# A change to a kernel

A Trainium2 kernel in Tile. Each change is traced through the code before it is run; then its result is given, and at the end why.

## The inputs

From the reference program:

~~~python
kernel_name = 'mk_gnn_ffn_d1_gnn_r8_61fc6c'
~~~

The reference program's inputs, by name, type and shape:

~~~text
x: float32 [384, 1024]
src: int32 [12288]
dst: int32 [12288]
edge_type_5: int32 [12288]
L0_gnn_edge_type_weights: float32 [4]
L0_gnn_wq: float32 [1024, 1024]
L0_gnn_bq: float32 [1024]
L0_gnn_wk: float32 [1024, 1024]
L0_gnn_bk: float32 [1024]
L0_gnn_wv: float32 [1024, 1024]
L0_gnn_bv: float32 [1024]
L0_gnn_wiq: float32 [1024, 1024]
L0_gnn_biq: float32 [1024]
L0_gnn_wik: float32 [1024, 1024]
L0_gnn_bik: float32 [1024]
L0_gnn_wiv: float32 [1024, 1024]
L0_gnn_biv: float32 [1024]
L0_gnn_wo: float32 [1024, 1024]
L0_gnn_bo: float32 [1024]
L0_ffn_w1_w: float32 [512, 1024]
L0_ffn_w1_s: float32 [512]
L0_ffn_w2_w: float32 [512, 1024]
L0_ffn_w2_s: float32 [512]
L0_ffn_h1_w: float32 [512, 512]
L0_ffn_h1_s: float32 [512]
L0_ffn_h2_w: float32 [512, 512]
L0_ffn_h2_s: float32 [512]
L0_ffn_w3_w: float32 [1024, 512]
L0_ffn_w3_s: float32 [1024]
~~~

## The kernel

This version passes the check below. Parts that the changes do not touch are left out, as marked.

~~~python
# ... lines 1 to 4 stand in the diff
from concourse.masks import make_identity
from concourse._compat import with_exitstack
FP = mybir.dt.float32
FR = mybir.dt.float32r
BF = mybir.dt.bfloat16
HF = mybir.dt.float16
I32 = mybir.dt.int32
U16 = mybir.dt.uint16
AF = mybir.ActivationFunctionType
ALU = mybir.AluOpType
N = 384
F = 1024
FH = 512
E = 12288
H = 16
D = 64
P = 128
NT = N // P
KF = F // P
KH = FH // P
NCOL = E // P
# ... lines 26 to 33 stand in the diff
FAR = 1e30
BQ, BK, BV, BIQ, BIK, W1S, W2S, H1S, H2S = 0, 8, 16, 24, 32, 40, 44, 48, 52
NVEC = 56
@with_exitstack
def gnn_ffn_kernel(ctx: ExitStack, tc: tile.TileContext, x, edges, etw, vecs, rows,
                   wq, wiq, wk, wik, wv, wiv, wo, w1, w2, h1, h2, w3, out):
    nc = tc.nc
    const = ctx.enter_context(tc.tile_pool(name="const", bufs=1))
    wpool = ctx.enter_context(tc.tile_pool(name="weights", bufs=4))
    act = ctx.enter_context(tc.tile_pool(name="act", bufs=1))
    stage = ctx.enter_context(tc.tile_pool(name="stage", bufs=2))
    small = ctx.enter_context(tc.tile_pool(name="small", bufs=4))
    ps_mm = ctx.enter_context(tc.tile_pool(name="ps_mm", bufs=2, space=bass.MemoryType.PSUM))
    engines = mybir.EngineType
    order = ctx.enter_context(ExitStack())
    order.enter_context(tc.manual_schedule(
        engines={engines.SP, engines.Activation, engines.DVE, engines.PE}))
    xs = act.tile([P, NT, F], FP, name="xs")
    for queue, c in ((nc.sync, slice(0, FH)), (nc.scalar, slice(FH, F))):
        queue.dma_start(xs[:, 0, c], x[:P, c])
    for t in (1, 2):
        nc.sync.dma_start(xs[:, t, :], x[t * P:(t + 1) * P, :])
    ed = const.tile([P, 3, NCOL], I32, name="ed")
    nc.scalar.dma_start(ed, edges)
    wt = const.tile([P, 4], FP, name="wt")
    vec = const.tile([P, NVEC], FP, name="vec")
    row = const.tile([P, 2, F], FP, name="row")
    def load_small():
        nc.sync.dma_start(vec, vecs)
        nc.sync.dma_start(wt, bass.AP(tensor=etw.tensor, offset=etw.offset, ap=[[0, P], [1, 4]]))
    biv = const.tile([P, KF], FP, name="biv")
    def load_rows():
        nc.sync.dma_start(row, bass.AP(tensor=rows.tensor, offset=rows.offset + F,
                                       ap=[[0, P], [F, 2], [1, F]]))
# ... lines 68 to 80 stand in the diff
                    v[:, :, a:b], src[:, c0 + a:c0 + b].rearrange("(k p) n -> p k n", p=P)))
                if a == 0 and between:
                    between()
            views.append(v)
            at += k * n
        return views
    ident = const.tile([P, P], FP, name="ident")
    make_identity(nc, ident)
    eps = const.tile([P, 1], FP, name="eps")
# ... lines 90 to 98 stand in the diff
        if st is None:
            st = small.tile([P, 2, 6], FP, name="st")
            for i in range(2):
                statistics(t, st, i)
        mv = small.tile([P, 2], FP, name="mv")
        nc.vector.bn_aggr(mv, st.rearrange("p a b -> p (a b)"))
        sd = small.tile([P, 1], FP, name="sd")
        nc.scalar.activation(sd, mv[:, 1:2], AF.Sqrt, bias=eps, scale=1.0)
        rs = small.tile([P, 1], FP, name="rs")
        nc.vector.reciprocal(rs, sd)
        mr = small.tile([P, 1], FP, name="mr")
        nc.vector.scalar_tensor_tensor(mr, mv[:, 0:1], -1.0, rs, op0=ALU.mult, op1=ALU.mult)
        return mv, rs, mr
    def layernorm(t, xn, st=None):
        mv, rs, mr = moments(t, st)
        nc.vector.tensor_scalar(xn[:, :FH], xs[:, t, :FH], mv[:, 0:1], rs,
                                op0=ALU.subtract, op1=ALU.mult)
        nc.scalar.activation(xn[:, FH:], xs[:, t, FH:], AF.Identity, bias=mr, scale=rs)
    def matmul_T(w, src, o):
        nk = w.shape[1]
        ps = ps_mm.tile([P, 512], FP, tag="mm", name="ps")
        for k in range(nk):
            nc.tensor.matmul(ps[:, :N], lhsT=w[:, k, o * P:(o + 1) * P], rhs=src[:, k, :],
                             start=(k == 0), stop=(k == nk - 1))
        return ps[:, :N]
    def matmul_R(w, src, t):
        nk = w.shape[1]
        ps = ps_mm.tile([P, 512], FP, tag="mm", name="ps")
        for k in range(nk):
            nc.tensor.matmul(ps[:, :w.shape[2]], lhsT=src[:, k, t * P:(t + 1) * P], rhs=w[:, k, :],
                             start=(k == 0), stop=(k == nk - 1))
        return ps[:, :w.shape[2]]
    halves = lambda name, w: [(f"{name}{i}", [(w, i * FH, (i + 1) * FH)]) for i in range(2)]
    plan = (halves("wq", wq) + halves("wiq", wiq) + halves("wv", wv) + halves("wiv", wiv)
            + halves("wk", wk) + halves("wik", wik) + halves("wo", wo))
    ffn = [("w1", [(w1, 0, FH)]), ("w2", [(w2, 0, FH)]),
           ("h12", [(h1, 0, FH), (h2, 0, FH)]), ("w3", [(w3, 0, F)])]
    early = []
# ... lines 137 to 143 stand in the diff
    lows = const.tile([P, len(pieces)], FP, name="lows")
    def inspect(raws):
        for raw in raws:
            at = lows.shape[1] - len(pieces)
            w, i = pieces.pop(0)
            nc.sync.dma_start(raw, bass.AP(tensor=w.tensor, offset=w.offset + i * P * F,
                                           ap=[[F, P], [1, F]]))
            low = raw.bitcast(U16).rearrange("p (f two) -> p f two", two=2)[:, :, 0]
            nc.scalar.activation(junk, low, AF.Copy, accum_out=lows[:, at:at + 1])
    q2T = act.tile([P, KF, N], FP, name="q2T")
    xT = act.tile([P, KF, N], FP, tag="xT", name="xT")
    with tc.tile_pool(name="edge", bufs=1) as ep, tc.tile_pool(name="krow", bufs=2) as krp, \
# ... lines 156 to 164 stand in the diff
        spare = ep.tile([P, CHUNK], FP, name="spare")
        nc.gpsimd.iota(spare, pattern=[[P, CHUNK]], base=CELLS, channel_multiplier=1,
                       allow_small_or_imprecise_dtypes=True)
        later = jp.bitcast(FP)
        bare = ep.tile([P, NT, N], FP, name="bare")
        edf = ep.tile([P, 2, NCOL], FP, name="edf")
        key = ep.tile([P, NCOL], FP, name="key")
        keyr = ep.tile([NCOL, P], FP, name="keyr")
        sp = ep.tile([P, 4, 4], FP, name="sp")
        sts = [small.tile([P, 2, 6], FP, name="st") for _ in range(NT)]
        mvs, sds, rss, mrs, xn = {}, {}, {}, {}, {}
        wide, narrow = slice(0, FH), slice(FH, F)
# ... lines 177 to 180 left out
        def deviation(t):
            mvs[t] = small.tile([P, 2], FP, name="mv")
            nc.vector.bn_aggr(mvs[t], sts[t].rearrange("p a b -> p (a b)"))
            sds[t] = small.tile([P, 1], FP, name="sd")
            nc.scalar.activation(sds[t], mvs[t][:, 1:2], AF.Sqrt, bias=eps, scale=1.0)
        def scales(t):
            rss[t] = small.tile([P, 1], FP, name="rs")
            nc.vector.reciprocal(rss[t], sds[t])
            mrs[t] = small.tile([P, 1], FP, name="mr")
            nc.vector.scalar_tensor_tensor(mrs[t], mvs[t][:, 0:1], -1.0, rss[t],
                                           op0=ALU.mult, op1=ALU.mult)
            xn[t] = stage.tile([P, F], FP, tag="stage", name="xn")
        def normal(t):
            nc.vector.tensor_scalar(xn[t][:, wide], xs[:, t, wide], mvs[t][:, 0:1], rss[t],
                                    op0=ALU.subtract, op1=ALU.mult)
            nc.scalar.activation(xn[t][:, narrow], xs[:, t, narrow], AF.Identity, bias=mrs[t],
                                 scale=rss[t])
        pts = {}
        def turned(t):
            for g in range(2):
                pts[t, g] = ps_up.tile([P, 4, P], FP, tag="up", name="pt")
                for i in range(4):
                    k = 4 * g + i
                    nc.tensor.transpose(pts[t, g][:, i, :], xn[t][:, k * P:(k + 1) * P], ident)
        def evicted(t, g, copy):
            copy(xT[:, 4 * g:4 * g + 4, t * P:(t + 1) * P], pts.pop((t, g)))
        with tc.tile_pool(name="ps_up", bufs=5, space=bass.MemoryType.PSUM) as ps_up:
# ... lines 208 to 218 left out
            evicted(0, 0, nc.scalar.copy)
# ... lines 220 to 222 left out
            evicted(0, 1, nc.scalar.copy)
# ... lines 224 to 229 left out
            evicted(1, 0, nc.scalar.copy)
            nc.vector.scalar_tensor_tensor(key, edf[:, 0, :], float(N), edf[:, 1, :],
                                           op0=ALU.mult, op1=ALU.add)
            turned(2)
            kt = ps_mm.tile([P, 512], FP, tag="mm", name="kt")
            nc.tensor.transpose(kt[:NCOL, :P], key, ident)
            evicted(1, 1, nc.scalar.copy)
            evicted(2, 0, nc.vector.tensor_copy)
            evicted(2, 1, nc.scalar.copy)
            nc.vector.tensor_copy(keyr, kt[:NCOL, :P])
            nc.sync.dma_start(keyd, keyr)
        nc.vector.scalar_tensor_tensor(sp[:, 0, :], wt, -1.0, wt, op0=ALU.mult, op1=ALU.max)
# ... lines 242 to 251 stand in the diff
        val = ep.tile([P, NCOL], FP, name="val")
        def values():
            ty = ep.tile([P, NCOL], I32, name="ty")
            nc.vector.tensor_scalar(ty, ed[:, 2, :], 3.0, None, op0=ALU.add)
            ty3 = ep.tile([P, NCOL], I32, name="ty3")
# ... lines 257 to 263 stand in the diff
        def keys(c0):
            n = min(CHUNK + DEEP - 1, NCOL - c0)
            kr = krp.tile([P, CHUNK + DEEP - 1, P], FP, tag="kr", name="kr")
            src = keyd[c0:c0 + n, :]
            nc.sync.dma_start(kr[:, :n, :], bass.AP(tensor=src.tensor, offset=src.offset,
                                                    ap=[[0, P], [P, n], [1, P]]))
            return kr.rearrange("p c j -> p (c j)")
        def flight(c):
            return DEEP if c // 16 in DENSE else DEEP - 1
        def targets(c0, krf):
            for j in range(CHUNK):
# ... lines 275 to 277 left out
                nc.vector.scalar_tensor_tensor(jk[:, :w], krf[:, j * P:j * P + w], key[:, c:c + 1],
                                               later[:, :w], op0=ALU.is_equal, op1=ALU.mult,
                                               accum_out=cnt[:, c:c + 1])
            s = slice(c0, c0 + CHUNK)
            lost = krp.tile([P, CHUNK], FP, tag="lost", name="lost")
            nc.vector.scalar_tensor_tensor(lost, cnt[:, s], 0.0, spare, op0=ALU.is_gt, op1=ALU.mult)
            nc.vector.tensor_tensor(cell[:, s], key[:, s], lost, op=ALU.max)
        sent = []
        def after(ins, earlier):
            tc.add_manual_dep(ins, earlier.name, mybir.DependencyInfo(
                mybir.DependencyClass.Sync, mybir.DependencyReason.DATA), reason="table")
        def scatter(c0):
            for c in range(c0, c0 + CHUNK):
                i = nc.gpsimd.indirect_dma_start(
                    out=tab, in_=val[:, c:c + 1], in_offset=None,
                    out_offset=bass.IndirectOffsetOnAxis(ap=cell[:, c:c + 1], axis=0)).ins
                for other in sent[max(c - flight(c) + 1, 0):]:
                    tc.declare_no_dep(i, other, reason="no cell in common")
# ... lines 296 to 302 stand in the diff
            c0 = next(asked, None)
            if c0 is not None:
                krs.append(keys(c0))
        def chunk(more=True):
            c0 = len(sent)
            targets(c0, krs.pop(0))
            if c0 == 0:
                values()
            scatter(c0)
            if more:
                ask()
        ask()
        ask()
        nc.sync.dma_start(cells, bare)
        def project(src, name, bias):
            dst = act.tile([P, KF, N], FP, tag="t", name=name, bufs=2)
            for half in range(2):
                (w,) = queue.pop(0)
                for i in range(4):
                    o = 4 * half + i
                    ps = matmul_T(w, src, i)
                    nc.scalar.activation(dst[:, o, :], ps, AF.Identity, bias=bias[:, o:o + 1])
                prefetch()
            return dst
        def minus(to, a, b):
            nc.vector.tensor_tensor(to, a, b, op=ALU.subtract)
        def quarters(src, n):
            return [src[:, k:k + HK, r:r + n] for r in (0, n) for k in (0, HK)]
        def row_sums(src, n, **place):
            sums = act.tile([P, 4, HK, n], FP, name="sums", **place)
            s1, s2, s3, s4 = (sums[:, i] for i in range(4))
            a11, a12, a21, a22 = quarters(src, n)
            minus(s3, a11, a21)
            nc.vector.tensor_add(s1, a21, a22)
            minus(s2, s1, a11)
            minus(s4, a12, s2)
            return s1, s2, s3, s4
        def blocks(at=0):
            left, right = queue[at][0], queue[at + 1][0]
# ... lines 342 to 353 stand in the diff
                for k in range(HK):
                    nc.tensor.matmul(ps[o // 2][:, o % 2, :HN], lhsT=w[:, k, o * P:(o + 1) * P],
# ... lines 356 to 362 stand in the diff
            c11, c12, c21, c22 = (dst[:, o:o + HK, r:r + HN] for r, o in
                                  ((0, 0), (0, HK), (HN, 0), (HN, HK)))
            def plus(to, ps, more):
                for p in range(2):
                    o = slice(2 * p, 2 * p + 2)
                    nc.vector.tensor_add(to[:, o, :], ps[p], more[:, o, :])
            def finish(to, ps, more, column):
                for o in range(4):
                    nc.vector.scalar_tensor_tensor(
                        to[:, o, :], ps[o // 2][:, o % 2, :], bias[:, column + o:column + o + 1],
                        more[:, o, :], op0=ALU.add, op1=ALU.add)
            m1 = product(b11, a11)
# ... lines 375 to 383 stand in the diff
            m2 = product(b21, a12)
            beside[2]()
            finish(c11, m2, c11, 0)
            minus(b21, b21, b11)
            m5 = product(b12, s1)
            plus(c12, m5, c12)
            finish(c22, m5, c21, HK)
            beside[3]()
            finish(c12, product(b22, s4), c12, HK)
            finish(c21, product(b21, a22), c21, 0)
            for _ in range(2):
                queue.pop(0)
                prefetch()
# ... lines 397 to 404 stand in the diff
            ask()
            chunk(False)
            prefetch()
            ask()
            sums_x = row_sums(xT, HN, tag="k2T")
# ... lines 410 to 425 stand in the diff
            def product_R(steps):
                ps = ps_st.tile([P, 512], FP, tag="st", name="ps")
                for i, (x, w) in enumerate(steps):
                    nc.tensor.matmul(ps, lhsT=x, rhs=w, start=i == 0, stop=i == len(steps) - 1)
                return ps
            def block(x, w):
                return product_R([(x[:, k, :], w[:, k, :]) for k in range(HK)])
            def last_tile(half):
# ... lines 434 to 449 stand in the diff
            add(c21, m7, c12)
            add(c11, m2, c11)
            minus(b21, b21, b11)
# ... lines 453 to 470 stand in the diff
    k2T = act.tile([P, KF, N], FP, tag="k2T", name="k2T")
    ps_ff = ctx.enter_context(tc.tile_pool(name="ps_ff", bufs=4, space=bass.MemoryType.PSUM))
    late = ctx.enter_context(tc.tile_pool(name="late", bufs=1))
# ... lines 474 to 484 stand in the diff
            inspect([raw[:, i, :] for i in range(NT)])
        inspect([stage.tile([P, F], FP, tag="stage", name="raw") for _ in range(n)])
    with tc.tile_pool(name="attn", bufs=1) as ap, \
            tc.tile_pool(name="ps_pt", bufs=2, space=bass.MemoryType.PSUM) as ps_pt:
# ... lines 489 to 506 stand in the diff
            for j in range(2):
                sc = bank("sc")
                r = slice(j * D, (j + 1) * D)
                nc.tensor.matmul(sc[:, :N], lhsT=q2T[r, pair, t * P:(t + 1) * P],
                                 rhs=k2T[r, pair, :], start=True, stop=True)
                out.append(sc)
            return out
        def exponentials(u, scs):
            t = u % NT
            es[u] = []
            dens[u] = small.tile([P, 2], FP, name="den")
# ... lines 518 to 524 stand in the diff
                es[u].append(e)
        def normalised(u):
            rd = small.tile([P, 2], FP, name="rd")
            nc.vector.reciprocal(rd, dens.pop(u))
            for j, e in enumerate(es[u]):
                nc.vector.tensor_scalar(e, e, rd[:, j:j + 1], None, op0=ALU.mult)
        def transposed(u):
            pair, t = divmod(u, NT)
            out = []
            for j, e in enumerate(es.pop(u)):
                pt = ps_pt.tile([P, NT, P], FP, tag="pt", name="pp")
                for m in range(NT):
                    nc.tensor.transpose(pt[:, m, :], e[:, m * P:(m + 1) * P], ident)
                out.append((pTs[pair % 2][:, j * NT:(j + 1) * NT, t * P:(t + 1) * P], pt))
            return out
        def weighted(pair):
            av = ps_mm.tile([P, 512], FP, tag="mm", name="av")
            for m in range(NT):
                for j in range(2):
                    h = 2 * pair + j
                    nc.tensor.matmul(av[j * D:(j + 1) * D, :N], lhsT=v2[:, m, h * D:(h + 1) * D],
                                     rhs=pTs[pair % 2][:, j * NT + m, :],
                                     start=(m == 0), stop=(m == NT - 1))
            nc.scalar.activation(aT[:, pair, :], av[:, :N], AF.Identity,
                                 bias=biv[:, pair:pair + 1])
        units = H // 2 * NT
# ... lines 551 to 561 stand in the diff
            for u, sc in zip(new, scs):
                exponentials(u, sc)
            if s >= 2 and max(slots[s - 2]) >= NT * pairs + NT - 1:
                weighted(pairs)
                pairs += 1
            for i in range(2):
                if i < len(old):
                    pt = transposed(old[i])
                    nc.vector.tensor_copy(*pt[0])
                    nc.scalar.copy(*pt[1])
# ... lines 572 to 600 stand in the diff
    def remainder(lo, full, hi):
        nc.vector.tensor_tensor(lo, full, hi.bitcast(FP), op=ALU.subtract)
    def transpose_x2(t):
        for g in range(2):
            pt = ps_out.tile([P, 4, P], FP, tag="out", name="pt")
            for i in range(4):
                k = 4 * g + i
                nc.tensor.transpose(pt[:, i, :], xn[:, t, k * P:(k + 1) * P], ident)
# ... lines 609 to 646 stand in the diff
            for n, (w, x, k) in enumerate(todo):
                nc.tensor.matmul(ps[:, rows], lhsT=w[:, k, o * P:(o + 1) * P], rhs=x[:, k, rows],
                                 start=n == 0, stop=n == len(todo) - 1)
        def products(w, src):
            return [(w, src[i], k) for i in parts for k in range(w.shape[1])]
        def accumulate(groups, nk):
            for k in range(nk):
                for ps, operands in groups:
                    for i in parts:
                        l, r = operands(i, k)
                        nc.tensor.matmul(ps, lhsT=l, rhs=r, start=(i, k) == (0, 0),
                                         stop=(i, k) == (len(parts) - 1, nk - 1))
        taken = []
        def bank():
            taken.append(len(taken) % 3)
            if taken[-1] == 2:
                return ps_mm.tile([P, 512], FP, tag="mm", name="ps")
            return ps_ff.tile([P, 512], FP, tag="ff", name="ps")
        if not fast:
            plan.extend(ffn)
            for _ in ffn:
                prefetch()
            (w1s,), (w2s,), h12, (w3s,) = [queue.pop(0) for _ in ffn]
            transpose_x2(NT - 1)
            x2T = [act.tile([P, KF, N], FP, tag="xT", name="x2T")]
            nc.vector.tensor_add(x2T[0], x2[0].bitcast(FP), x2[1].bitcast(FP))
        else:
            (w1s,), (w2s,) = early
            h12, (w3s,) = [load_w(*p, rounded=True) for p in ffn[2:]]
            x2T = x2
        def hidden():
            a = act.tile([P, KF, N], FR if fast else FP, tag="t", name="g", bufs=2)
            return [a[:, i * KH:(i + 1) * KH, :] for i in parts]
# ... lines 680 to 682 left out
        if fast:
            two, one = slice(0, 2 * P), slice(2 * P, N)
            for n, (o, w) in enumerate(order_ff[:3]):
                if n == 2:
                    transpose_x2(NT - 1)
                ahead[o, id(w)] = bank()
                mm_T(ahead[o, id(w)], products(w, x2T), o, two)
        for o in range(KH):
            ps = []
            for w in (w1s, w2s):
                p = ahead.get((o, id(w)))
                if p is None:
                    p = bank()
                    mm_T(p, products(w, x2T), o, slice(0, N))
# ... lines 697 to 705 stand in the diff
                nc.scalar.copy(g[0][:, o, :], full)
                remainder(g[1][:, o, :], full, g[0][:, o, :])
        loaded = small.tile([P, 1], FP, name="loaded")
        nc.scalar.activation(loaded, eps, AF.Gelu)
        for w, s in zip(h12, (H1S, H2S)):
            g2 = hidden()
            for some in (range(3), range(3, KH)):
                ps = [(bank()[:, :N], lambda i, k, o=o: (w[:, k, o * P:(o + 1) * P], g[i][:, k, :]))
# ... lines 714 to 720 stand in the diff
                        remainder(g2[1][:, o, :], full, g2[0][:, o, :])
            g = g2
        y = act.tile([P, NT, F], FP, tag="t", name="y", bufs=2)
        half = FH // 2
        ends = [(t, a, a + FH) for t in range(NT) for a in (0, FH)][:-1]
        ends += [(NT - 1, FH, FH + half), (NT - 1, FH + half, F)]
        for some in (ends[:3], *([e] for e in ends[3:])):
            ps = [(bank()[:, :b - a], lambda i, k, t=t, a=a, b=b: (
                g[i][:, k, t * P:(t + 1) * P], w3s[:, k, a:b])) for t, a, b in some]
            accumulate(ps, KH)
            for (t, a, b), (p, _) in zip(some, ps):
                nc.vector.tensor_mul(y[:, t, a:b], p, row[:, 1, a:b])
                nc.vector.tensor_add(y[:, t, a:b], y[:, t, a:b], xs[:, t, a:b])
                nc.sync.dma_start(out[t * P:(t + 1) * P, a:b], y[:, t, a:b])
    with tc.If(low_bits == 0, preferred_fallthrough_block=True) as exact:
# ... lines 736 to 739 left out
def kernel(**inputs):
    import numpy as np
    import concourse.bacc as bacc
    from concourse.bass_utils import run_bass_kernel_spmd
    a = {k: np.asarray(v) for k, v in inputs.items()}
# ... lines 745 to 748 left out
    ins = {
        "x": np.ascontiguousarray(a["x"]),
        "edges": np.ascontiguousarray(np.stack(
            [a[n].reshape(NCOL, P).T for n in ("src", "dst", "edge_type_5")], axis=1)),
        "etw": np.ascontiguousarray(g("edge_type_weights")),
        "vecs": np.ascontiguousarray(np.concatenate(
            [col(g(n)) for n in ("bq", "bk", "bv", "biq", "bik")]
            + [col(f(n)) for n in ("w1_s", "w2_s", "h1_s", "h2_s")], axis=1)),
        "rows": np.ascontiguousarray(np.stack([g("biv"), g("bo"), f("w3_s")])),
        **{n: T(g(n)) for n in ("wq", "wiq", "wk", "wik", "wv", "wiv", "wo")},
# ... lines 759 to 761 left out
    args = [nc.dram_tensor(f"in_{n}", v.shape, mybir.dt.from_np(v.dtype), kind="ExternalInput").ap()
            for n, v in ins.items()]
    out = nc.dram_tensor("out", (N, F), FP, kind="ExternalOutput").ap()
    with tile.TileContext(nc) as tc:
        gnn_ffn_kernel(tc, *args, out)
    r = run_bass_kernel_spmd(nc, [{f"in_{n}": v for n, v in ins.items()}], core_ids=[0])
    return r.results[0]["out"]
~~~

## The check

Each version is built for the chip and then run in the instruction-level simulator with its race detector on. The run must end, and the outputs must be finite and agree with the reference within bounds. A version can fail by a data race, a semaphore race, a deadlock, NaN or inf, wrong values, a read of memory that it has not written, or a refusal by the build. The simulator fills memory that was never written with NaN and refuses most reads of bytes that still belong to an earlier tile. Tile gives a tile its slot at its first write; tiles of one tag take their slots in the order in which the code first writes them, while other ready work may be reordered; a deadlock over slots is found when the kernel is built. The race detector takes semaphore waits and drains, with what follows from them, as order. Queue order serves between TensorE's matmuls and transposes, except in the row-tile case below; on another engine it does not order a compute instruction's write after an earlier compute instruction's read, whatever the distance. It also counts as data races, when nothing orders them, two engines on one PSUM bank and 32-partition quadrant, reads included; two matmuls from different row tiles of one tiling mode into one bank and quadrant; and two Pool instructions in which different Q7 cores both read or both write the same 16 partitions, the cores being counted from each operand's start partition. A wait on an engine's compute instruction covers its earlier compute instructions. Most reads of SBUF or PSUM bytes last written under another tensor's name are refused, padding included.

## Change 1, to the kernel above

~~~diff
--- before.py
+++ after.py
@@ -1,4 +1,5 @@
 from contextlib import ExitStack
+from itertools import chain
 import concourse.bass as bass
 import concourse.tile as tile
 from concourse import mybir
@@ -26,8 +27,7 @@
 HN = N // 2
 HK = KF // 2
 DEEP = 3
-DENSE = (0, 1, 2, 4)
-AHEAD = 3
+DENSE = (0, 1, 2, 4, 5)
 CHUNK = 8
 CELLS = N * N
 EPS = 1e-5
@@ -68,13 +68,13 @@
         with nc.allow_non_contiguous_dma(reason="a number per feature"):
             nc.sync.dma_start(biv, bass.AP(tensor=rows.tensor, offset=rows.offset,
                                            ap=[[1, P], [P, KF]]))
-    def load_w(name, parts, rounded=False, between=None):
+    def load_w(name, parts, rounded=False, late=False, between=None):
         w = wpool.tile([P, 8 * FH], FR if rounded else FP, tag="w", name=name)
         views, at = [], 0
         for src, c0, c1 in parts:
             k, n = src.shape[0] // P, c1 - c0
             v = w[:, at:at + k * n].rearrange("p (k n) -> p k n", k=k)
-            queue = nc.gpsimd if rounded else nc.sync
+            queue = nc.gpsimd if rounded or late else nc.sync
             cuts = (0, n // 2, n) if between else (0, n)
             for a, b in zip(cuts, cuts[1:]):
                 tc.keep_in_program_order(queue.dma_start(
@@ -90,9 +90,8 @@
     nc.vector.memset(eps, EPS)
     ones = const.tile([P, 1], FP, name="ones")
     nc.vector.memset(ones, 1.0)
-    negw = const.tile([P, 4], FP, name="negw")
-    biks = const.tile([P, KF], FP, name="biks")
-    nmask = const.tile([P, NT, N], FP, name="nmask")
+    w8 = const.tile([P, 4], FP, name="w8")
+    mask = const.tile([P, NT, N], FP, name="mask")
     def statistics(t, st, i):
         nc.vector.bn_stats(st[:, i, :], xs[:, t, i * FH:(i + 1) * FH])
     def moments(t, st=None):
@@ -137,7 +136,8 @@
     queue = []
     def prefetch(between=None):
         if plan:
-            queue.append(load_w(*plan.pop(0), between=between))
+            name, parts = plan.pop(0)
+            queue.append(load_w(name, parts, late=name[:2] == "wo", between=between))
     prefetch(load_small)
     pieces = [(w, i) for w in (w1, w2, h1, h2, w3)
               for i in range(w.shape[0] * w.shape[1] // (P * F))]
@@ -156,9 +156,9 @@
             tc.tile_pool(name="table", bufs=1, space=bass.MemoryType.DRAM) as dram:
         tab = dram.tile([CELLS + CHUNK * P, 1], FP, name="tab")
         keyd = dram.tile([NCOL, P], FP, name="keyd")
-        nc.gpsimd.memset(nmask, 0.0)
+        nc.gpsimd.memset(mask, 0.0)
         for t in range(NT):
-            nc.gpsimd.affine_select(nmask[:, t, :], nmask[:, t, :], pattern=[[1, N]], base=-t * P,
+            nc.gpsimd.affine_select(mask[:, t, :], mask[:, t, :], pattern=[[1, N]], base=-t * P,
                                     channel_multiplier=-1, compare_op=ALU.not_equal, fill=1.0)
         jp = ep.tile([P, DEEP * P], I32, name="jp")
         nc.gpsimd.iota(jp, pattern=[[1, DEEP * P]], base=0, channel_multiplier=-1)
@@ -242,10 +242,10 @@
         nc.scalar.activation(sp[:, 1, :], sp[:, 0, :], AF.Exp, scale=-1.0)
         nc.scalar.activation(sp[:, 2, :], sp[:, 1, :], AF.Ln, bias=1.0, scale=1.0)
         nc.vector.tensor_scalar(later, jp, 0.0, None, op0=ALU.is_gt)
-        nc.vector.tensor_scalar(bare, nmask, 0.0, FAR, op0=ALU.is_equal, op1=ALU.mult)
+        nc.vector.tensor_scalar(bare, mask, 0.0, -8.0 * FAR, op0=ALU.is_equal, op1=ALU.mult)
         nc.vector.scalar_tensor_tensor(sp[:, 3, :], wt, 0.0, sp[:, 2, :], op0=ALU.max, op1=ALU.add)
-        nc.vector.tensor_scalar(negw, sp[:, 3, :], -1.0, None, op0=ALU.mult)
-        nc.vector.scalar_tensor_tensor(bare, nmask, negw[:, 3:4], bare, op0=ALU.mult, op1=ALU.add)
+        nc.vector.tensor_scalar(w8, sp[:, 3, :], 8.0, None, op0=ALU.mult)
+        nc.vector.scalar_tensor_tensor(bare, mask, w8[:, 3:4], bare, op0=ALU.mult, op1=ALU.add)
         cells = tab[:CELLS, 0].rearrange("(t p m) -> p t m", t=NT, p=P)
         cnt = ep.tile([P, NCOL], FP, name="cnt")
         cell = ep.tile([P, NCOL], I32, name="cell")
@@ -257,7 +257,7 @@
             nc.vector.tensor_single_scalar(ty3, ty, 3, op=ALU.bitwise_and)
             for j in range(4):
                 vj = ep.tile([P, NCOL], FP, tag="vj", name="vj")
-                nc.vector.tensor_scalar(vj if j else val, ty3, float(j), negw[:, j:j + 1],
+                nc.vector.tensor_scalar(vj if j else val, ty3, float(j), w8[:, j:j + 1],
                                         op0=ALU.is_equal, op1=ALU.mult)
                 if j:
                     nc.vector.tensor_add(val, val, vj)
@@ -296,7 +296,6 @@
                 for other in sent[max(c - DEEP, 0):max(c - flight(c) + 1, 0)]:
                     after(i, other)
                 sent.append(i)
-        nc.vector.tensor_scalar(biks, vec[:, BIK:BIK + KF], -0.125, None, op0=ALU.mult)
         krs = []
         asked = iter(range(0, NCOL, CHUNK))
         def ask():
@@ -342,12 +341,13 @@
             return left[:, :HK, :], right[:, :HK, :], left[:, HK:, :], right[:, HK:, :]
         def third(at=0):
             b11, b12, b21, b22 = blocks(at)
-            t3 = tp.tile([P, HK, FH], FP, tag="t3", name="t3")
-            minus(t3, b22, b12)
-            return t3
-        def first():
-            b11, b12, b21, b22 = blocks()
-            minus(b12, b12, b11)
+            minus(b12, b22, b12)
+        def paired(w, g):
+            w = w.rearrange("p k (g h c) -> p k g h c", h=2, c=P)[:, :, g]
+            return [w[:, k:k + HK, :, h] for k in (0, HK) for h in (0, 1)]
+        def paired_third(w):
+            b11, b12, b21, b22 = paired(w, slice(0, 2))
+            minus(b12, b22, b12)
         def product(w, x):
             ps = [ps_st.tile([P, 2, 256], FP, tag="st", name="ps") for _ in range(2)]
             for o in range(4):
@@ -356,7 +356,7 @@
                                      rhs=x[:, k, :], start=(o % 2, k) == (0, 0),
                                      stop=(o % 2, k) == (1, HK - 1))
             return [p[:, :, :HN] for p in ps]
-        def project_fast(src, sums, t3, dst, bias, beside):
+        def project_fast(src, sums, dst, bias, beside):
             b11, b12, b21, b22 = blocks()
             s1, s2, s3, s4 = sums
             a11, a12, a21, a22 = quarters(src, HN)
@@ -375,9 +375,10 @@
             for p in range(2):
                 nc.scalar.copy(c11[:, 2 * p:2 * p + 2, :], m1[p])
             beside[0]()
-            m7 = product(t3, s3)
-            nc.vector.tensor_add(b11, b11, t3)
+            m7 = product(b12, s3)
+            nc.vector.tensor_add(b11, b11, b12)
             beside[1]()
+            minus(b12, b22, b11)
             m6 = product(b11, s2)
             plus(c12, m6, c11)
             plus(c21, m7, c12)
@@ -397,8 +398,7 @@
             return dst
         nothing = lambda: None
         inputs = [*range(HK, KF), *range(HK)]
-        with tc.tile_pool(name="third", bufs=1) as tp, \
-                tc.tile_pool(name="ps_st", bufs=6, space=bass.MemoryType.PSUM) as ps_st:
+        with tc.tile_pool(name="ps_st", bufs=6, space=bass.MemoryType.PSUM) as ps_st:
             prefetch()
             chunk(False)
             prefetch()
@@ -410,16 +410,13 @@
             chunk()
             load_rows()
             qT = project(xT, "qT", vec[:, BQ:])
-            t3 = third()
-            first()
+            third()
             chunk()
             sums_q = row_sums(qT, HN, tag="v2")
-            t3s = []
-            project_fast(qT, sums_q, t3, q2T, vec[:, BIQ:],
-                         [chunk, chunk, chunk, lambda: t3s.append(third(2))])
+            project_fast(qT, sums_q, q2T, vec[:, BIQ:],
+                         [nothing, lambda: (chunk(), chunk()), chunk, lambda: third(2)])
             vT = act.tile([P, KF, N], FP, tag="t", name="vT", bufs=2)
-            project_fast(xT, sums_x, t3s.pop(), vT, vec[:, BV:],
-                         [first, chunk, chunk, lambda: (t3s.append(third(2)), chunk())])
+            project_fast(xT, sums_x, vT, vec[:, BV:], [nothing, chunk, chunk, chunk])
             v2 = act.tile([P, NT, F], FP, tag="v2", name="v2")
             (a11, a12, a21, a22), (b11, b12, b21, b22) = quarters(vT, P), blocks()
             c11, c12, c21, c22 = (v2[:, t, c:c + FH] for t in (0, 1) for c in (0, FH))
@@ -434,16 +431,16 @@
                 return product_R([(vT[:, k, 2 * P:], queue[half][0][:, k, :]) for k in inputs])
             def add(to, ps, more):
                 nc.vector.tensor_add(to, ps, more)
-            t3 = t3s.pop()
             nc.scalar.copy(c11, block(a11, b11))
             s1, s2, s3, s4 = row_sums(vT, P, tag="t", bufs=2)
+            chunk()
+            nc.scalar.copy(v2[:, 2, FH:], last_tile(1))
+            third()
+            chunk()
             nc.scalar.copy(v2[:, 2, :FH], last_tile(0))
-            chunk()
-            nc.vector.tensor_add(b11, b11, t3)
-            nc.scalar.copy(v2[:, 2, FH:], last_tile(1))
-            chunk()
+            nc.vector.tensor_add(b11, b11, b12)
+            m7 = block(s3, b12)
             minus(b12, b22, b11)
-            m7 = block(s3, t3)
             m6 = block(s2, b11)
             m2 = block(a12, b21)
             add(c12, m6, c11)
@@ -453,18 +450,18 @@
             m5 = block(s1, b12)
             add(c12, m5, c12)
             add(c22, m5, c21)
-            t3 = third(2)
+            third(2)
             add(c12, block(s4, b22), c12)
             add(c21, block(a22, b21), c21)
             for _ in range(2):
                 queue.pop(0)
                 prefetch()
-            read = nc.gpsimd.dma_start(nmask, cells).ins
+            read = nc.gpsimd.dma_start(mask, cells).ins
             for i in sent[-DEEP:]:
                 after(read, i)
             biased = lambda t: lambda: nc.vector.tensor_add(xs[:, t, :], xs[:, t, :], row[:, 0, :])
             kT = act.tile([P, KF, N], FP, tag="t", name="kT", bufs=2)
-            project_fast(xT, sums_x, t3, kT, vec[:, BK:], [first, *(biased(t) for t in range(NT))])
+            project_fast(xT, sums_x, kT, vec[:, BK:], [biased(t) for t in range(NT)] + [lambda: paired_third(queue[2][0])])
     wik = [queue.pop(0)[0] for _ in range(2)]
     wos = [queue.pop(0)[0] for _ in range(2)]
     aT = act.tile([P, KF, N], FP, tag="xT", name="aT")
@@ -474,11 +471,15 @@
     junk = late.tile([P, F], BF, name="junk")
     def bank(name="ps"):
         return ps_ff.tile([P, 512], FP, tag="ff", name=name)
-    def out_steps(ps, t, half, k0, k1):
+    begun = {}
+    def out_steps(ps, t, half, k0, k1, end=KF, start=0):
         for k in range(k0, k1):
             nc.tensor.matmul(ps, lhsT=aT[:, k, t * P:(t + 1) * P], rhs=wos[half][:, k, :],
-                             start=k == 0, stop=k == KF - 1)
-        return k1
+                             start=k == start, stop=k == end - 1)
+    def begin(t, half, k0, k1):
+        ps, _, start = begun.get((t, half)) or (bank(), k0, k0)
+        out_steps(ps, t, half, k0, k1, start=start)
+        begun[t, half] = ps, k1, start
     def inspect_more(trio, n=0):
         if trio:
             raw = act.tile([P, NT, F], FP, tag="t", name="raw", bufs=2)
@@ -489,18 +490,51 @@
         pTs = [act.tile([P, KF, N], FP, tag="t", name="pTa", bufs=2),
                ap.tile([P, 2 * NT, N], FP, name="pTb")]
         es, dens = {}, {}
-        def project_k2():
-            for o in range(KF):
-                ps = ps_mm.tile([P, 512], FP, tag="mm", name="ps")
-                for k in inputs:
-                    nc.tensor.matmul(ps[:, :N], lhsT=wik[o // 4][:, k, o % 4 * P:(o % 4 + 1) * P],
-                                     rhs=kT[:, k, :], start=k == inputs[0], stop=k == inputs[-1])
-                    if k == inputs[-1]:
-                        nc.scalar.activation(k2T[:, o, :], ps[:, :N], AF.Identity,
-                                             bias=biks[:, o:o + 1], scale=-0.125)
-                        if o % 4 == 3:
-                            early.append(load_w(*ffn[o // 4], rounded=True))
-                    yield
+        s1, s2, s4 = (ap.tile([P, HK, HN], FP, name=f"s{i}") for i in (1, 2, 4))
+        a11, a12, a21, a22 = quarters(kT, HN)
+        def project_k2(half, g, lag):
+            b11, b12, b21, b22 = paired(wik[half], g)
+            c = k2T[:, 4 * half:4 * half + 4, :].rearrange("p (g h) n -> p g h n", h=2)[:, g]
+            c11, c12, c21, c22 = (c[:, :, h, r:r + HN] for r in (0, HN) for h in (0, 1))
+            n = g.stop - g.start
+            def copies(ps):
+                nc.scalar.copy(c11, ps)
+                nc.scalar.copy(c12, ps)
+                nc.vector.tensor_add(b11, b11, b12)
+            def finish(to, ps, more, h):
+                for i in range(n):
+                    o = BIK + 4 * half + 2 * (g.start + i) + h
+                    nc.vector.scalar_tensor_tensor(to[:, i, :], ps[:, i, :], vec[:, o:o + 1],
+                                                   more[:, i, :], op0=ALU.add, op1=ALU.add)
+            def m2(ps):
+                finish(c11, ps, c11, 0)
+                minus(b21, b21, b11)
+            def m7(ps):
+                nc.vector.tensor_add(c22, ps, c12)
+                minus(b12, b22, b11)
+            def m5(ps):
+                nc.vector.tensor_add(c12, ps, c12)
+                finish(c22, ps, c22, 1)
+            waiting = []
+            for w, x, use in ((b11, a11, copies), (b21, a12, m2),
+                              (b11, s2, lambda ps: nc.vector.tensor_add(c12, ps, c12)),
+                              (b12, a21, m7), (b21, a22, lambda ps: finish(c21, ps, c22, 0)),
+                              (b12, s1, m5), (b22, s4, lambda ps: finish(c12, ps, c12, 1))):
+                ps = ps_mm.tile([P, 2, 256], FP, tag="mm", name="ps")
+                for i in range(n):
+                    for k in range(HK):
+                        nc.tensor.matmul(ps[:, i, :HN], lhsT=w[:, k, i, :], rhs=x[:, k, :],
+                                         start=(i, k) == (0, 0), stop=(i, k) == (n - 1, HK - 1))
+                        if waiting and i * HK + k == lag - 1:
+                            waiting.pop()()
+                        yield
+                waiting.append(lambda ps=ps[:, :n, :HN], use=use: use(ps))
+                if lag == 0:
+                    waiting.pop()()
+            for left in waiting:
+                left()
+            if g.stop == 2:
+                early.append(load_w(*ffn[half], rounded=True))
         def scores(u):
             pair, t = divmod(u, NT)
             out = []
@@ -518,7 +552,7 @@
             for j, sc in enumerate(scs):
                 e = ap.tile([P, N], FP, tag="e", name="e", bufs=9)
                 lo = small.tile([P, 1], FP, name="lo")
-                nc.vector.tensor_tensor_reduce(e, sc[:, :N], nmask[:, t, :], 1.0, 3e38,
+                nc.vector.tensor_tensor_reduce(e, sc[:, :N], mask[:, t, :], -0.125, 3e38,
                                                op0=ALU.add, op1=ALU.min, accum_out=lo)
                 nc.scalar.activation(e, e, AF.Exp, bias=lo, scale=-1.0,
                                      accum_out=dens[u][:, j:j + 1])
@@ -551,11 +585,15 @@
         slots = [[0], *([u, u + 1] for u in range(1, units - 1, 2)), [units - 1]]
         loaded = small.tile([P, 1], FP, name="loaded")
         nc.scalar.activation(loaded, eps, AF.Exp)
-        k2 = project_k2()
-        done, pairs, left = 0, 0, (KF - AHEAD) * KF
-        for _ in range(AHEAD * KF):
-            next(k2)
-        begun = []
+        nc.vector.tensor_add(s1, a21, a22)
+        minus(s2, s1, a11)
+        for step, _ in enumerate(project_k2(0, slice(0, 2), 0)):
+            if step == 2 * HK:
+                minus(a21, a11, a21)
+                minus(s4, a12, s2)
+        paired_third(wik[1])
+        k2 = chain(*(project_k2(1, slice(g, g + 1), 3) for g in range(2)))
+        steps, done, pairs = 2 * 7 * HK, 0, 0
         for s, new in enumerate(slots):
             old = slots[s - 1] if s else []
             scs = [scores(u) for u in new]
@@ -572,29 +610,31 @@
                 if i < len(new):
                     normalised(new[i])
                 if i == 0:
-                    share = min(7 + -(-(left - 7) * s // (len(slots) - 3)), left) - done
+                    share = min(10 + -(-(steps - 10) * s // 8), steps) - done
                     for _ in range(share):
                         next(k2)
                     done += share
-                    if s >= len(slots) - 2:
-                        if not begun:
-                            begun.append((bank(), 0))
-                        ps, k = begun.pop()
-                        begun.append((ps, out_steps(ps, 0, 0, k, k + 3)))
-            if s in (1, 3, 5, 7, 9, 10):
+                    if done == steps:
+                        for _ in k2:
+                            pass
+                    if s in (9, 10):
+                        ps = ps_mm.tile([P, 512], FP, tag="mm", name="ps")
+                        out_steps(ps, 0, s - 9, 0, HK, HK)
+                        half = slice((s - 9) * FH, (s - 8) * FH)
+                        nc.vector.tensor_add(xs[:, 0, half], ps, xs[:, 0, half])
+                    elif s == 11:
+                        begin(0, 0, HK, HK + 2)
+                        begin(0, 1, HK, HK + 1)
+                    elif s == 12:
+                        begin(0, 0, HK + 2, KF - 1)
+                        begin(0, 1, HK + 1, KF - 1)
+            if s in (1, 2, 3, 4, 5, 7, 9, 10):
                 inspect_more(False, 1)
-        out_steps(begun[0][0], 0, 0, KF - 2, KF - 1)
-        begun = [(begun[0][0], KF - 1), (bank(), KF - 1)]
-        out_steps(begun[1][0], 0, 1, 0, KF - 2)
+        begin(1, 0, 0, KF - 1)
         pt = transposed(units - 1)
         nc.scalar.copy(*pt[0])
         nc.vector.tensor_copy(*pt[1])
-        out_steps(begun[1][0], 0, 1, KF - 2, KF - 1)
-        begun.append((bank(), 4))
-        out_steps(begun[2][0], 1, 0, 0, 4)
         weighted(pairs)
-        out_steps(begun[2][0], 1, 0, 4, KF - 1)
-        begun[2] = (begun[2][0], KF - 1)
     ps_out = ctx.enter_context(tc.tile_pool(name="ps_out", bufs=2, space=bass.MemoryType.PSUM))
     xn = act.tile([P, NT, F], FP, tag="v2", name="xn")
     x2 = [act.tile([P, KF, N], FR, tag=tag, name="x2") for tag in ("q2T", "k2T")]
@@ -609,38 +649,43 @@
             hi, lo = (x[:, 4 * g:4 * g + 4, t * P:(t + 1) * P] for x in x2)
             nc.scalar.copy(hi, pt)
             remainder(lo, pt, hi)
-    def multiply_out(t, half):
-        ps, k = begun.pop(0) if begun else (bank(), 0)
-        out_steps(ps, t, half, k, KF)
+    def multiply_out(t, half, upto=KF):
+        if (t, half) not in begun:
+            begun[t, half] = bank(), 0, 0
+        ps, k, start = begun[t, half]
+        out_steps(ps, t, half, k, upto, start=start)
+        begun[t, half] = ps, upto, start
         return ps
     def add_out(ps, t, half, st):
         c = slice(half * FH, (half + 1) * FH)
         nc.vector.tensor_add(xs[:, t, c], ps, xs[:, t, c])
         statistics(t, st, half)
     inspect_more(True)
-    for t in range(NT):
+    for t in range(NT - 1):
         st = small.tile([P, 2, 6], FP, name="st")
-        add_out(multiply_out(t, 0), t, 0, st)
-        if t == 2:
-            transpose_x2(1)
-            fl = ps_mm.tile([P, 512], FP, tag="mm", name="fl")
-            nc.tensor.matmul(fl[:1, :1], lhsT=any_low, rhs=ones, start=True, stop=True)
-            flag = const.tile([1, 1], I32, name="flag")
-            nc.vector.tensor_copy(flag, fl[:1, :1])
-        ps = multiply_out(t, 1)
-        if t == 2:
-            low_bits = nc.values_load(flag[0:1, 0:1], min_val=0, max_val=P)
-        add_out(ps, t, 1, st)
+        for half in range(2):
+            add_out(multiply_out(t, half), t, half, st)
         layernorm(t, xn[:, t, :], st)
-        if t == 0:
-            inspect_more(True, 1)
-        elif t == 1:
-            transpose_x2(0)
-            inspect_more(True)
-            assert not pieces
-            any_low = small.tile([P, 1], FP, name="any_low")
-            nc.vector.tensor_reduce(any_low, lows, axis=mybir.AxisListType.X, op=ALU.max)
-            nc.vector.tensor_scalar(any_low, any_low, 1.0, None, op0=ALU.min)
+        inspect_more(t > 0, 2 - 2 * t)
+    assert not pieces
+    last = multiply_out(2, 0)
+    transpose_x2(0)
+    any_low = small.tile([P, 1], FP, name="any_low")
+    nc.vector.tensor_reduce(any_low, lows, axis=mybir.AxisListType.X, op=ALU.max)
+    nc.vector.tensor_scalar(any_low, any_low, 1.0, None, op0=ALU.min)
+    st = small.tile([P, 2, 6], FP, name="st")
+    add_out(last, 2, 0, st)
+    multiply_out(2, 1, HK)
+    transpose_x2(1)
+    fl = ps_mm.tile([P, 512], FP, tag="mm", name="fl")
+    nc.tensor.matmul(fl[:1, :1], lhsT=any_low, rhs=ones, start=True, stop=True)
+    flag = const.tile([1, 1], I32, name="flag")
+    nc.vector.tensor_copy(flag, fl[:1, :1])
+    last = multiply_out(2, 1)
+    low_bits = nc.values_load(flag[0:1, 0:1], min_val=0, max_val=P)
+    add_out(last, 2, 1, st)
+    layernorm(2, xn[:, 2, :], st)
+    ffp = ctx.enter_context(tc.tile_pool(name="ffp", bufs=2))
     def rest(fast):
         parts = range(2 if fast else 1)
         def mm_T(ps, todo, o, rows):
@@ -697,9 +742,9 @@
                 else:
                     mm_T(p, products(w, x2T), o, one)
                 ps.append(p[:, :N])
-            sl = stage.tile([P, N], FP, tag="sl", name="sl")
+            sl = ffp.tile([P, N], FP, tag="sl", name="sl")
             nc.scalar.activation(sl, ps[0], AF.Silu, scale=vec[:, W1S + o:W1S + o + 1])
-            full = stage.tile([P, N], FP, tag="gf", name="gf") if fast else g[0][:, o, :]
+            full = ffp.tile([P, N], FP, tag="gf", name="gf") if fast else g[0][:, o, :]
             nc.vector.scalar_tensor_tensor(full, ps[1], vec[:, W2S + o:W2S + o + 1], sl,
                                            op0=ALU.mult, op1=ALU.mult)
             if fast:
@@ -714,7 +759,7 @@
                       for o in some]
                 accumulate(ps, KH)
                 for o, (p, _) in zip(some, ps):
-                    full = stage.tile([P, N], FP, tag="gf", name="gf") if fast else g2[0][:, o, :]
+                    full = ffp.tile([P, N], FP, tag="gf", name="gf") if fast else g2[0][:, o, :]
                     nc.scalar.activation(full, p, AF.Gelu, scale=vec[:, s + o:s + o + 1])
                     if fast:
                         nc.vector.tensor_copy(g2[0][:, o, :], full)
~~~

### Trace

1. Diff in order.
   - Constants: `DENSE` gains 5, `AHEAD` goes, `chain` is imported.
   - `load_w(late=)` moves the `wo` loads to the gpsimd queue.
   - `negw`/`biks`/`nmask` become `w8`/`mask`, with the -0.125 factor moved.
   - `third` and `first` become an in-place `b12`; pool `third` goes.
   - The v2 block is reordered; `paired_third(queue[2][0])` is new.
   - `begin` uses `begun` as a dict; `out_steps` gains `end` and `start`.
   - `project_k2` becomes a seven-product generator on ps_mm tag "mm", with `lag`.
   - `scores` scaling, step shares, `begin` calls and `inspect` counts change.
   - The output tail is unrolled; `ffp` replaces `stage` for "sl" and "gf".

2. Is the scaling consistent? `bare` was 1e30 off the mask and is now -8e30. `w8` is 8w where `negw` was -w. `(sc + mask) * -0.125` gives 1e30 for absent cells and -(score/8 + w) for the others. k2 now carries the unscaled bias from `vec[:, o:o+1]` with o = BIK + 4·half + 2·(g.start+i) + h, the same feature block that c addresses. This agrees with the old values if the scale is applied ahead of the minimum; the Trainium skill does not say.

3. Does the in-place `b12` keep the algebra? `third` makes b12 = b22-b12. m7 uses it, and then b11 + b12 = b11+b22-b12. `minus(b12, b22, b11)` then yields the original b12-b11, emitted before m5 reads it. In v2, `last_tile(1)` reads the whole right half before `third()`, and `last_tile(0)` precedes the change to b11. Every reader of an old value is emitted ahead of the overwrite.

4. Is the k2 algebra right? `paired` on [P,8,512] gives [P,4,g,128] blocks. T3 is in b12. M1 goes to c11 and c12; then M2; b21 becomes b21-T2; M6 goes into c12; M7 (with a21 = a11-a21) plus c12 gives c22; b12 becomes T1. c21 = M4+U3, and c22 and c12 take M5 and M3. The sums match. At step 2·HK = 8 in the first half, a21 is overwritten before product 4 and after s1 read it. The values hold for both halves, since s3 stays in a21.

5. With lag 3, is any operand read too early? The use of product j is emitted after k=2 of product j+1. T2 (use 1) is ready before product 3, T4 (use 2) before product 5, and T1 (use 4) before product 6. No operand is early.

6. How many "mm" slots does the lagged generator hold? `ps_mm` has `bufs=2`. Product j's tile is held until its use is emitted, while product j+1's tile is first written at its k=0. So from k=0 until the use after k=2, both slots are held. Does another "mm" tile appear in that window? `weighted` makes `av = ps_mm.tile(... tag="mm")`, so the shares decide.

7. Shares: steps = 2·7·4 = 56, and the target is min(10 + ceil(46·s/8), 56).
   - s=0: 10; s=1: 16; s=2: 10+12 = 22; s=3: 28; s=4: 33; s=5: 39; s=6: 45; s=7: 51; s=8: 56.
   - Each product of the second half is 4 matmuls, since n = 1, and each generator has 28.

8. When does `weighted` run? The condition is `max(slots[s - 2]) >= NT * pairs + NT - 1`. At s=2, slots[0] = [0], and 0 < 2. At s=3, slots[1] = [1,2], and 2 >= 2, so `weighted(0)` is emitted at s=3 before that step's share. The state then is done = 22: five products complete, and product 6 has k=0 and k=1 emitted. Resuming after yield 20 appended product 5's use to `waiting`; it is popped only at matmul 23. Both slots are therefore held, by products 5 and 6.

9. Can product 5's slot be freed first? Its use is `finish(c21, ps, c22, 0)` on VectorE, emitted in the s=3 share. In code order at s=3:
   - PE: scores, `av` matmuls, `transposed(old[0])`, then product 6 k=2.
   - VectorE: `tensor_tensor_reduce` for the new units, `nc.vector.tensor_copy(*pt[0])`, `normalised`, then `finish`.

   `manual_schedule` names DVE and PE and is entered near the top. No printed line closes `order`. On those engines the code order therefore stands.

10. The chain: the first `av` matmul needs a "mm" slot. The older slot is freed only after `finish` of product 5, and `finish` sits behind `tensor_copy(*pt[0])` on VectorE. That copy reads transposes which sit behind `av` on PE. Freeing product 6's slot instead needs its remaining matmuls, which are also behind `av`. The cycle closes.

11. Did the previous code have this? The old generator consumed each tile at its own last k, before the next tile, so it held at most one slot and `av` had the other. The difference is the lag. At s=5 (unit 5 lies in slots[3]) done = 33, that is 5 into the second generator: product 2 has k=0 and use 1 is pending, so the same block recurs. At s=6, 39 is 11 in: k=2 is emitted, use 2 is done, and one slot is free.

12. Would reordering open it? If VectorE could take `finish` ahead of the copy, it would be ready, since product 5's matmuls precede `av`. That needs manual order to have ended; lines such as 177 to 180 and 208 to 229 are left out, though nothing printed shows an end.

13. Other places.
   - `inspect` uses 8 + 3 + 2 + 3 = 16 pieces, equal to 4+4+2+2+4.
   - "ff" banks at s=12: two in `begun` plus two scores, four of four.
   - `begin(0, 0, HK, ...)` at s=11 reads aT pairs 4 and 5, whose `weighted` calls come at s=9 and s=11 ahead of it.
   - At s=9 pairs 0 to 3 are done (the last at s=8), so the first-half `out_steps` reads written data.
   - w1 and w2 wait for wik's last readers, emitted earlier.

14. Weighing: the arithmetic, shapes and first writes hold. The one fault is the slot cycle at s=3, fixed by the code order and found when the kernel is built. The forecast is a deadlock over the two "mm" slots; the remaining doubt is whether manual order still holds there.

Verdict before the run: it deadlocks (chance of passing: 14 in 100).

### Result

The version deadlocked.

~~~text
DeadlockException: Deadlock detected!
Tile w2_2170 (needed by I-2171, InstDMACopy from kernel.py::80) is waiting for a slot of tag 'w' of pool 'weights' (bufs=4); all of that tag's slots are held by w1_1598, wik1_1324, wo0_1485, wo1_1487.
Tile av_1784 (needed by I-1785, InstMatmult from kernel.py::579) is waiting for a slot of tag 'mm' of pool 'ps_mm' (bufs=2); all of that tag's slots are held by ps_1731, ps_1738.
Tile raw_1972 (needed by I-1973, InstDMACopy from kernel.py::149) is waiting for a slot of tag 'stage' of pool 'stage' (bufs=2); all of that tag's slots are held by raw_1830, raw_1895.
If the tiles on a line above must be live at the same time, raise bufs= for their tag or give some of them another tag.
  line 810, in kernel: with tile.TileContext(nc) as tc:
~~~

## Trying a fix

Steps 6 to 11 found it: the message's av_1784 waits for tag 'mm' while ps_1731 and ps_1738, products 5 and 6, hold both slots. The tags 'w' and 'stage' wait behind. Shares must end on whole products of four matmuls, leaving one slot to `weighted`.

~~~diff
--- before.py
+++ after.py
@@ -611,5 +611,5 @@
                     normalised(new[i])
                 if i == 0:
-                    share = min(10 + -(-(steps - 10) * s // 8), steps) - done
+                    share = min(12 + 4 * -(-(steps - 12) * s // 32), steps) - done
                     for _ in range(share):
                         next(k2)
~~~

The totals become 12, 20, 24, 32, 36, 40, 48, 52 and 56, all multiples of four, so only the last product's tile is held whenever `av` is first written, at s=3 and s=5 too. The 40 steps before s=6 complete the first generator, whose blocks unit 12 reads, and s=8 still drains the rest. A race that the deadlock hid remains the main risk; a pass is likely. Chance of passing: 82 in 100.

The patched version passed the check.

The pass confirms that whole-product shares end the slot cycle; nothing ran on a chip. The patch cures the fault without a dependency. It gives up the smoother spread: shares are now 12, 8, 4, 8, 4, 4, 8, 4, 4. "Shares must end on whole products" is too strong: three matmuls in also leaves one tile. "Whenever `av` is first written" fails from s=9, when none is held. Only both recurrences together were tested.

## Why change 1 failed

The deciding rule is that a slot stays taken until its tile's last use, and engines in manual order cannot bring that use ahead of code emitted earlier. It comes from `manual_schedule`, `bufs=2` and the message. What protected these lines before was the old `project_k2`: it emitted the `activation` on `ps` at that tile's own last k, before the yield, so a suspended generator held at most one "mm" slot and `av` could take the other.

On a chip. The build stops while the instructions are being ordered, so no program exists and nothing reaches a chip.

The trace in hindsight. Steps 7 to 10 decided it, and their numbers hold: done = 22 before s=3, two slots held, `av` ahead of the pending `finish`. Step 12 rested on left-out lines; the deadlock bears out the fixed order. Step 11's recurrence at s=5 was not run separately; the patched version reaches it at 36, two whole products into the second generator. Step 2's scaling stayed conditional; the patched version keeps it and passes on values. The 16 pieces and four "ff" banks of step 13 also stand unchanged in the pass.

To carry over. When a generator is changed to defer a tile's use past the next tile's first write, count the slots of that tag at each point where it is suspended, and check whether other code there asks for the same tag before the deferred use is emitted.
